# A change to a kernel

A Trainium2 kernel in raw Bass. Each change is traced through the code before it is run; then its result is given, and at the end why.

## The inputs

From the reference program:

~~~python
kernel_name = 'mk_macaron_d1_jaxref_r8_663ae5'
_drawn_inputs = setup_inputs
def setup_inputs(seed: int=0):
    np.random.seed(seed)
    _w = jnp.asarray
    def _L0_attn_setup():
        import jax, jax.numpy as jnp
        import numpy as np
        import math
        DIM_EMB = 128
        DIM_QK = 128
        DIM_V = 128
        NORM_FACT = 1.0 / math.sqrt(DIM_EMB)
        key = jax.random.key(seed)
        k0, k1, k2, k3 = jax.random.split(key, 4)
        x = jax.random.normal(k0, (4, 512, DIM_EMB), dtype=jnp.float32)
        s = 1.0 / math.sqrt(DIM_EMB)
        Wq = jax.random.uniform(k1, (DIM_QK, DIM_EMB), jnp.float32, -s, s)
        Wk = jax.random.uniform(k2, (DIM_QK, DIM_EMB), jnp.float32, -s, s)
        Wv = jax.random.uniform(k3, (DIM_V, DIM_EMB), jnp.float32, -s, s)
        return {'x': x, 'Wq': Wq, 'Wk': Wk, 'Wv': Wv}
    _L0_attn_in = _L0_attn_setup()
    def _L0_ffn_setup():
        import jax, jax.numpy as jnp
        import numpy as np
        TOP_K = 8
        key = jax.random.key(seed)
        ks = jax.random.split(key, 6)
        B, S, D, F, E = (2, 128, 128, 64, 64)
        x = jax.random.normal(ks[0], (B, S, D), dtype=jnp.float32)
        centroids = jax.random.normal(ks[1], (E, D), dtype=jnp.float32) * 0.05
        expert_biases = jnp.zeros((E,), dtype=jnp.float32)
        Ws_up = jax.random.normal(ks[2], (D, F), dtype=jnp.float32) / np.sqrt(D)
        Ws_down = jax.random.normal(ks[3], (F, D), dtype=jnp.float32) / np.sqrt(F)
        W_up = jax.random.normal(ks[4], (E, D, F), dtype=jnp.float32) / np.sqrt(D)
        W_down = jax.random.normal(ks[5], (E, F, D), dtype=jnp.float32) / np.sqrt(F)
        return {'x': x, 'centroids': centroids, 'expert_biases': expert_biases, 'Ws_up': Ws_up, 'Ws_down': Ws_down, 'W_up': W_up, 'W_down': W_down}
    _L0_ffn_in = _L0_ffn_setup()
    _d = {'L0_attn_x': _L0_attn_in['x'], 'L0_attn_Wq': _L0_attn_in['Wq'], 'L0_attn_Wk': _L0_attn_in['Wk'], 'L0_attn_Wv': _L0_attn_in['Wv'], 'L0_ffn_centroids': _L0_ffn_in['centroids'], 'L0_ffn_expert_biases': _L0_ffn_in['expert_biases'], 'L0_ffn_Ws_up': _L0_ffn_in['Ws_up'], 'L0_ffn_Ws_down': _L0_ffn_in['Ws_down'], 'L0_ffn_W_up': _L0_ffn_in['W_up'], 'L0_ffn_W_down': _L0_ffn_in['W_down']}
    _x0 = _d['L0_attn_x']
    _d['L0_attn_x'] = jax.random.normal(jax.random.fold_in(jax.random.key(seed), 1), (1, 2048, 128), dtype=_x0.dtype)
    del _x0
    return _d
def setup_inputs(seed=0):
    import zlib
    import numpy as np
    out = dict(_drawn_inputs(seed))
    spreads = {'L0_ffn_expert_biases': (0.0, 0.1)}
    factors = {}
    for name, (base, spread) in spreads.items():
        noise = np.random.default_rng([zlib.crc32(name.encode()), seed]).standard_normal(out[name].shape)
        drawn = base * np.exp(spread * noise) if base else spread * noise
        out[name] = jnp.asarray(drawn.astype(out[name].dtype))
    for name, factor in factors.items():
        out[name] = (out[name] * factor).astype(out[name].dtype)
    return out
~~~

## The kernel

This version passes the check below. Parts that the changes do not touch are left out, as marked.

~~~python
import itertools
from contextlib import ExitStack
import concourse.bass as bass
from concourse import mybir
F32 = mybir.dt.float32
F32R = mybir.dt.float32r
ALU = mybir.AluOpType
ACT = mybir.ActivationFunctionType
AX = mybir.AxisListType.X
P = 128
CH = 512
TPC = CH // P
EPS = 1e-5
TOP = 8
LAG = 4
NG, NGP = 3, 5
NH = 4
NB = 6
EARLY = 4
STORE = 30
GT = 2
# ... lines 22 to 25 left out
LOWEST = -3.4e38
TINY = 1e-15
def macaron_kernel(nc, x_d, wup_d, wdn_d, wsup_d, wsdn_d, cent_d, bias_d, wq_d, wk_d, wv_d, gates_d, out_d):
    T, D = x_d.shape
    E = cent_d.shape[1]
    F = wsup_d.shape[1]
    assert D == P and 2 * F == P and 2 * E == P and T % CH == 0
    NT = T // P
    NCH = T // CH
    PAIRS = E // 2
    UNITS = PAIRS + 1
    NQ = NT // GT
    GW = GT * P
    KB = T // CH
    NORM = 1.0 / float(D) ** 0.5
    NR = 4
    WP = 8
    PW = E * F // WP
    x_v = x_d.rearrange("(t p) d -> p t d", p=P)
    out_v = out_d.rearrange("(t p) d -> p t d", p=P)
    with ExitStack() as ctx:
        def sb(name, shape, dt=F32, stack=ctx):
            return stack.enter_context(nc.sbuf_tensor(name, shape, dt))
        def sem(name):
            return ctx.enter_context(nc.semaphore(name))
        x = sb("x", [P, NT, D])
        ident = sb("ident", [P, P])
        spread = sb("spread", [P, E], F32R)
        wup = [sb("wup_hi", [P, E * F], F32R), sb("wup_lo", [P, E * F], F32R)]
        wdn = [sb("wdn_hi", [P, PAIRS, D], F32R), sb("wdn_lo", [P, PAIRS, D], F32R)]
        early = ctx.enter_context(ExitStack())
        xnT_b = [sb("xnT_hi_b", [P, 2, CH], F32R, early)]
        xn_b, _ = sb("xn_b", [P, TPC, D], F32, early), sb("gap_b", [P, CH], F32, early)
        xnT_b.append(sb("xnT_lo_b", [P, 2, CH], F32R, early))
        biased_b, aff_b = sb("biased_b", [P, TPC, E], F32, early), sb("aff_b", [P, TPC, E], F32, early)
        early.close()
# ... lines 62 to 75 stand in the diff
        rs = sb("rs", [P, 2, 4, TPC])
        rec = sb("rec", [P, TPC, E])
        sil = sb("sil", [P, TPC, E])
        rest = sb("rest", [P, TPC, E])
        top = sb("top", [P, TPC, TOP])
        wsum = sb("wsum", [P, 2, TPC])
        cw2 = sb("cw2", [P, TPC, 2 * E])
        ffn = ctx.enter_context(ExitStack())
        sel = sb("sel", [P, EARLY, 2, F], F32R, ffn)
        gates = sb("gates", [E, CH], F32, ffn)
        wide = sb("wide", [P, NB, CH], F32, ffn)
        xnT_a = [sb("xnT_hi_a", [P, 2, CH], F32R, ffn), sb("xnT_lo_a", [P, 2, CH], F32R, ffn)]
        xn_a = sb("xn_a", [P, TPC, D], F32, ffn)
        biased_a, aff_a = sb("biased_a", [P, TPC, E], F32, ffn), sb("aff_a", [P, TPC, E], F32, ffn)
# ... lines 90 to 100 stand in the diff
        xnT, xn = [xnT_a, xnT_b], [xn_a, xn_b]
        biased, aff = [biased_a, biased_b], [aff_a, aff_b]
        pT = [sb("pT_hi", [P, 2, NT, GW], F32R), sb("pT_lo", [P, 2, NT, GW], F32R)]
        prow = sb("prow", [P, T])
        pmax = sb("pmax", [P, KB])
# ... lines 106 to 112 stand in the diff
        gate = [bank[3][:, :], bank[1][:, :]]
        yacc = [bank[0], bank[1]]
        mp, mq = bank[2], bank[3]
        tb, ob = [bank[2], bank[3]], [bank[0], bank[1]]
        s_x = [sem(f"x_in{c}") for c in range(NCH)]
        s_small, s_bias = sem("small_in"), sem("bias_in")
        s_raw = [sem(f"raw_in{i}") for i in range(NR)]
        s_out = sem("out_stored")
        s_pool = sem("pool_step")
        s_id, s_spread = sem("ident_made"), sem("spread_made")
        s_wh, s_wl = sem("small_hi_made"), sem("small_lo_made")
        s_whi = sem("weight_piece_hi")
        s_w = sem("weight_piece_split")
        s_sel = sem("sel_piece_made")
        s_gates, s_gout = sem("gates_copied"), sem("gates_stored")
        s_wide = [sem(f"gates_spread{i}") for i in range(NB)]
        s_hid, s_gate = sem("hidden_ready"), sem("gate_ready")
        s_silu, s_gated = sem("silu_done"), sem("gated_done")
        s_ghi, s_glo, s_glop = sem("gated_hi_done"), sem("gated_lo_done_dve"), sem("gated_lo_done_pool")
        s_down = sem("down_done")
        s_dve = sem("dve_step")
        p_st, p_rs, p_xn, p_xT, p_hi, p_lo = (sem("p_" + n) for n in ("stats", "rstd", "xn", "xT", "hi", "lo"))
        p_aff, p_affs, p_bias, p_max, p_sil, p_top, p_w, p_inv, p_cw, p_cwT, p_cwr = (
            sem("p_" + n) for n in ("aff", "aff_read", "biased", "max", "sil", "top", "w", "inv", "cw", "cwT", "cwT_read"))
# ... lines 137 to 151 stand in the diff
            return n * PAIRS + u
        def nth_spread(u, n):
            return n // NCH * EARLY + u - 1
# ... lines 155 to 161 left out
        def lows(U, pool):
            units = [u for u in range(UNITS) if on_pool(u) == pool]
            return U // UNITS * len(units) + sum(u <= U % UNITS for u in units)
        def wait_low(eng, U):
            pool = on_pool(U % UNITS)
# ... lines 167 to 169 left out
        def gated_at(U):
            if on_pool(U % UNITS):
                return gated[:, (lows(U, True) - 1) % NG, :]
            return hid[U % NH]
        def low_part(eng, U):
            m = P if U % UNITS else F
            eng.wait_ge(s_ghi, U + 1)
            return eng.tensor_tensor(gpart[1][0:m, U % NGP, :], gated_at(U)[0:m, :],
                                     gpart[0][0:m, U % NGP, :].bitcast(F32), ALU.subtract)
        def wait_hid_free(eng, U):
            if on_pool(U % UNITS):
                eng.wait_ge(s_gated, nth_gated(U % UNITS, U // UNITS))
# ... lines 182 to 186 left out
        block = ctx.enter_context(nc.Block())
        @block.sync
        def _(sp):
# ... lines 190 to 197 stand in the diff
            def load_piece(k):
                if k >= NR:
                    sp.wait_ge(s_w, k - NR + 1)
                src = (wup_d, wdn_d)[k % 2][:, (k // 2) * PW:(k // 2 + 1) * PW]
                sp.dma_start(raw[:, k % NR, :], src).then_inc(s_raw[k % NR], 16)
# ... lines 203 to 210 left out
            for n in range(2 * NCH):
# ... lines 212 to 214 left out
                for u in range(1, UNITS):
# ... lines 216 to 218 left out
                    if n == 0 and w > NB + EARLY:
# ... lines 220 to 223 left out
                    if w > NB:
                        sp.wait_ge(s_gated, w - NB)
                    for e in range(2):
                        sp.dma_start(wide[e * F:(e + 1) * F, slot_of(u, n), :],
                                     gates_d[n, 2 * u - 2 + e, :].partition_broadcast(F)
                                     ).then_inc(s_wide[slot_of(u, n)], 16)
            for c in range(NCH):
                sp.wait_ge(e_x, NCH + c + 1)
                sp.dma_start(out_v[:, c * TPC:(c + 1) * TPC, :], x[:, c * TPC:(c + 1) * TPC, :]).then_inc(s_out, 16)
            sp.wait_ge(s_out, 16 * NCH)
        @block.gpsimd
        def _(pool):
            steps = [0]
            def link(ins):
                steps[0] += 1
                ins.then_inc(s_pool, 1)
# ... lines 240 to 245 left out
            def piece_lo(k):
                pool.wait_ge(s_whi, k + 1)
                nc.gpsimd.tensor_tensor(piece(k, 1), raw[:, k % NR, :], piece(k, 0).bitcast(F32), ALU.subtract).then_inc(s_w, 1)
# ... lines 249 to 251 left out
                link(nc.gpsimd.tensor_tensor(rec[:, :, :], rec[:, :, :], sil[:, :, :], ALU.mult))
                nc.gpsimd.tensor_tensor(rec[:, :, :], rec[:, :, :], rest[:, :, :], ALU.mult).then_inc(p_w, 1)
            def normed_weights(n):
# ... lines 255 to 260 stand in the diff
            link(nc.gpsimd.memset(mhalf[:, :], -0.5))
            for f in range(2):
                for c in range(NCH):
# ... lines 264 to 269 left out
                    for u in range(UNITS):
                        if on_pool(u):
                            low_part(nc.gpsimd, n * UNITS + u).then_inc(s_glop, 1)
                        if n == 0 and u % 2 == 0 and PRE + u // 2 < 2 * WP:
                            piece_lo(PRE + u // 2)
                        if c + 1 < NCH:
                            if u == 3:
                                rstd(0, n + 1, p_st, p_rs)
                            if u == 18:
                                weights(n + 1)
                            if u == 21:
# ... lines 281 to 288 stand in the diff
                U = n * UNITS + u
                m = P if u else F
                act.wait_ge(s_hid, U + 1)
                dst = hid[U % NH]
                if early_unit(u, n):
                    if nth_gated(u, n) > NB:
                        act.wait_ge(s_gated, nth_gated(u, n) - NB)
                    dst = wide[:, slot_of(u, n), :]
                nc.scalar.activation(dst[0:m, :], hid[U % NH][0:m, :], ACT.Silu).then_inc(s_silu, 1)
            def hi_unit(u, n):
                U = n * UNITS + u
                m = P if u else F
                if u:
                    act.wait_ge(s_gated, nth_gated(u, n))
# ... lines 303 to 306 left out
                nc.scalar.copy(gpart[0][0:m, U % NGP, :], gated_at(U)[0:m, :]).then_inc(s_ghi, 1)
            def pro_hi(n):
                act.wait_ge(p_xT, n + 1)
                nc.scalar.copy(xnT[n // NCH][0][:, n % 2, :], mp[:, :]).then_inc(p_hi, 1)
# ... lines 311 to 313 left out
            def pro_cwT(n):
                act.wait_ge(p_cwT, n + 1)
                if n % NCH == 0:
                    nc.scalar.copy(cwT[:, :], mp[:, :]).then_inc(p_cwr, 1)
                if n:
                    act.wait_ge(s_gout, 16 * n)
                nc.scalar.copy(gates[:, :], mp[0:E, :]).then_inc(s_gates, 1)
            def epi_y(n):
                act.wait_ge(s_down, (n + 1) * UNITS)
                if n:
                    act.wait_ge(e_yT, n)
# ... lines 325 to 334 stand in the diff
            def make_sel():
# ... lines 336 to 342 stand in the diff
            for f in range(2):
                for c in range(NCH):
                    n = f * NCH + c
                    if c == 0:
                        if f == 0:
# ... lines 348 to 350 left out
                                piece_hi(k)
                            pro_sil(n)
                            for k in range(6, PRE):
# ... lines 354 to 359 stand in the diff
                            silu_unit(u, n)
                        if n == 0 and u % 2 == 0 and PRE + u // 2 < 2 * WP:
                            piece_hi(PRE + u // 2)
                        if u or c:
                            hi_unit(*((u - 1, n) if u else (UNITS - 1, n - 1)))
# ... lines 365 to 370 left out
                                pro_cwT(n + 1)
                        if c:
                            if u == 5:
# ... lines 374 to 391 stand in the diff
                            act.wait_ge(a_mx, t + 1)
                        if t:
                            act.wait_ge(a_t, KB * (t - 1) + j + 1)
                        nc.scalar.activation(prow[:, j * CH:(j + 1) * CH], lrow[:, j * CH:(j + 1) * CH], ACT.Exp,
                                             bias=nmax[:, t % 2:t % 2 + 1], accum_out=psums[:, t, j:j + 1]).then_inc(a_exp, 1)
                    def turn_hi(t, q):
                        act.wait_ge(a_t, 4 * t + q + 1)
                        if t // GT >= 2 and t % GT == 0 and q == 0:
                            act.wait_ge(a_o, t // GT - 1)
                        nc.scalar.copy(pT[0][:, t // GT % 2, 4 * q:4 * q + 4, t % GT * P:(t % GT + 1) * P],
                                       tb[q % 2][:, :].rearrange("p (k n) -> p k n", n=P)).then_inc(a_thi, 1)
                    def o_copy(g):
# ... lines 404 to 410 stand in the diff
                        exp_bank(t, 0)
                        exp_bank(t, 1)
                        turn_hi(t, 0)
                        if t % GT == 0 and t // GT >= 2:
                            o_copy(t // GT - 2)
                        exp_bank(t, 2)
                        turn_hi(t, 1)
                        exp_bank(t, 3)
# ... lines 419 to 425 stand in the diff
                    o_copy(NQ - 1)
                    for u in range(LEAD):
                        silu_unit(u, NCH)
                    pro_cwT(NCH)
        @block.vector
        def _(dve):
            steps = [0]
            def link(ins):
                steps[0] += 1
                ins.then_inc(s_dve, 1)
                dve.wait_ge(s_dve, steps[0])
            def gate_unit(u, n):
                U = n * UNITS + u
# ... lines 439 to 450 left out
                nc.vector.tensor_tensor(gated_at(U), a, b, ALU.mult).then_inc(s_gated, 1)
            def lo_unit(u, n):
                if not on_pool(u):
                    low_part(nc.vector, n * UNITS + u).then_inc(s_glo, 1)
            def raw_stats(k, c, tiles):
                for i in tiles:
                    ins = nc.vector.bn_stats(stat[:, k, i, :], x[:, c * TPC + i, :])
                return ins
            def stats(k, c, done, tiles=range(TPC)):
                link(raw_stats(k, c, tiles))
                for i in range(TPC):
                    ins = nc.vector.bn_aggr(mv[:, k, i, :], stat[:, k, i, :])
                ins.then_inc(done, 1)
            def normed(k, n, c, dst, ready, done, tiles=range(TPC)):
# ... lines 465 to 470 left out
                for i in tiles:
                    nc.vector.tensor_scalar(dst[:, i, :], x[:, c * TPC + i, :], mv[:, k, i, 0:1],
                                            rs[:, k, 3, i:i + 1], ALU.subtract, ALU.mult).then_inc(done, 1)
            def pro_lo(n):
                dve.wait_ge(p_hi, n + 1)
                hi, lo = (a[:, n % 2, :] for a in xnT[n // NCH])
                nc.vector.tensor_tensor(lo, mp[:, :], hi.bitcast(F32), ALU.subtract).then_inc(p_lo, 1)
            def bc(ap):
                return ap.unsqueeze(1).to_broadcast([P, TPC, E])
            def pro_aff(n, step):
                f = n // NCH
                ps = mp[:, 0:TPC * E].rearrange("p (t e) -> p t e", e=E)
                if step == 0:
                    dve.wait_ge(p_aff, n + 1)
                    link(nc.vector.tensor_scalar(rec[:, :, :], ps, 0.0, 2 * TINY, ALU.is_ge, ALU.mult))
                    nc.vector.scalar_tensor_tensor(out=aff[f][:, :, :], in0=ps, scalar=TINY, in1=rec[:, :, :],
                                                   op0=ALU.subtract, op1=ALU.add).then_inc(p_affs, 1)
                else:
                    nc.vector.tensor_tensor(biased[f][:, :, :], ps, bc(bias[:, :]), ALU.add).then_inc(p_bias, 1)
            def pro_top(n, step):
# ... lines 491 to 494 left out
                if step == 1:
                    dve.wait_ge(p_bias, n + 1)
                    for i in range(TPC):
                        ins = nc.vector.max(top[:, i, :], b[:, i, :])
                    ins.then_inc(p_max, 1)
                if step == 2:
                    dve.wait_ge(p_max, n + 1)
                    for i in range(TPC):
                        ins = nc.vector.match_replace(rest[:, i, :], top[:, i, :], b[:, i, :], LOWEST)
                    link(ins)
                    nc.vector.tensor_tensor(rest[:, :, :], rest[:, :, :], b[:, :, :], ALU.not_equal).then_inc(p_top, 1)
            def first_weights(n):
# ... lines 507 to 512 left out
                inv = wsum[:, 1, :].unsqueeze(2).to_broadcast([P, TPC, E])
                nc.vector.tensor_tensor(rest[:, :, :].bitcast(F32R), rec[:, :, :], inv, ALU.mult)
                link(nc.vector.tensor_tensor(cw2[:, :, 0:E], rec[:, :, :], inv, ALU.mult))
                nc.vector.tensor_tensor(cw2[:, :, E:2 * E], cw2[:, :, 0:E], rest[:, :, :], ALU.subtract).then_inc(p_cw, 1)
# ... lines 517 to 521 left out
            def epi_x(n, c):
                dve.wait_ge(e_yT, n + 1)
                nc.vector.tensor_tensor(x[:, c * TPC:(c + 1) * TPC, :], x[:, c * TPC:(c + 1) * TPC, :],
# ... lines 525 to 535 stand in the diff
            def max_bank(t, j):
                dve.wait_ge(a_l, KB * t + j + 1)
                return nc.vector.reduce_max(pmax[:, j:j + 1], lrow[:, j * CH:(j + 1) * CH], AX)
            def row_max(t):
                if t >= 2:
                    dve.wait_ge(a_exp, KB * (t - 1))
# ... lines 542 to 545 left out
            nc.vector.tensor_tensor(spread[:, :], ident[:, 0:E], ident[:, E:2 * E], ALU.add).then_inc(s_spread, 1)
            for f in range(2):
                for c in range(NCH):
                    n = f * NCH + c
                    if c == 0:
# ... lines 551 to 558 stand in the diff
                            pro_aff(n, 0)
                            pro_aff(n, 1)
# ... lines 561 to 566 stand in the diff
                            lo_unit(*((u - 1, n) if u else (UNITS - 1, n - 1)))
                        if c + 1 < NCH:
                            if u == 0:
                                if f == 0:
                                    dve.wait_ge(s_x[c + 1], 16)
# ... lines 572 to 592 left out
                        if c:
                            if u == 9:
                                epi_x(n - 1, c - 1)
                            if f == 0:
# ... lines 597 to 628 stand in the diff
                                                pT[0][at].bitcast(F32), ALU.subtract).then_inc(a_tlo, 1)
                    def inverse(g):
# ... lines 631 to 636 stand in the diff
                        for i in range(GT):
                            ins = nc.vector.scalar_tensor_tensor(
                                out=x[:, GT * g + i, :], in0=ob[g % 2][:, GW + i * P:GW + (i + 1) * P],
                                scalar=pinv[:, g % 2, i, 0:1], in1=x[:, GT * g + i, :], op0=ALU.mult, op1=ALU.add)
                        ins.then_inc(a_x, 1)
                    for t in range(NT):
                        if t == T_XT:
                            normed(0, NCH, 0, xn[1], p_rs, p_xn)
                        for j in range(KB):
# ... lines 646 to 657 stand in the diff
                            stats(0, 0, p_st)
                        if t == T_XT:
                            pro_lo(NCH)
# ... lines 661 to 663 left out
                        if t > T_AFF:
                            pro_top(NCH, t - T_AFF - 1)
                    for j in range(KB):
# ... lines 667 to 674 stand in the diff
        def _(pe):
            def product(out, a, b):
                nc.tensor.matmul(out, a[0], b[1], start=True, stop=False)
                nc.tensor.matmul(out, a[1], b[0], start=False, stop=False)
                return nc.tensor.matmul(out, a[0], b[0], start=False, stop=True)
            def up(u, n):
                U = n * UNITS + u
# ... lines 682 to 686 left out
                product(hid[U % NH][0:P if u else F, :], w, [a[:, n % 2, :] for a in xnT[n // NCH]]).then_inc(s_hid, 1)
            def spread_gate(u, n):
                if early_unit(u, n):
                    if u > 2:
                        pe.wait_ge(s_gated, nth_gated(u - 2, n))
                    if u == 1:
                        pe.wait_ge(s_sel, n // NCH + 1)
                        if n:
                            pe.wait_ge(a_tlo, 4 * NT)
                    if u == 2 and n:
                        pe.wait_ge(a_x, NQ)
                    one = sel[:, u - 1, :, :].rearrange("p e f -> p (e f)")
                    nc.tensor.matmul(gate[(u + 1) % 2], one, cwT[:, :], start=True, stop=True).then_inc(s_gate, 1)
            def down(u, n):
                U = n * UNITS + u
                m = P if u else F
                if n == 0 and u and (u - 1) % (PAIRS // WP) == 0:
                    pe.wait_ge(s_w, 2 * ((u - 1) // (PAIRS // WP)) + 2)
                if u == 0 and n % NCH >= 2:
                    pe.wait_ge(e_y, n - 1)
                wait_low(pe, U)
                w = [a[:, u - 1, :] for a in wdn] if u else [a[:, :] for a in wsdn]
                g = [a[0:m, U % NGP, :] for a in gpart]
                y = yacc[n % 2][:, :]
                nc.tensor.matmul(y, w[0], g[1], start=(u == 0), stop=False)
                nc.tensor.matmul(y, w[1], g[0], start=False, stop=False)
                nc.tensor.matmul(y, w[0], g[0], start=False, stop=(u == UNITS - 1)).then_inc(s_down, 1)
            def turn(src, ps, done):
                for i in range(TPC):
                    ins = nc.tensor.transpose(ps[:, i * P:(i + 1) * P], src[:, i * P:(i + 1) * P], ident[:, :])
                ins.then_inc(done, 1)
            def turn_tiles(src, ps, ready, n, done):
                for i in range(TPC):
                    pe.wait_ge(ready, TPC * n + i + 1)
                    ins = nc.tensor.transpose(ps[:, i * P:(i + 1) * P], src[:, i, :], ident[:, :])
                ins.then_inc(done, 1)
            def pro_xT(n):
                if n:
                    pe.wait_ge(s_gates, n)
                turn_tiles(xn[n // NCH], mp, p_xn, n, p_xT)
            def pro_aff(n):
                pe.wait_ge(p_lo, n + 1)
                for i in range(TPC):
                    ins = product(mp[:, i * E:(i + 1) * E], [a[:, n % 2, i * P:(i + 1) * P] for a in xnT[n // NCH]], cen)
                ins.then_inc(p_aff, 1)
            def pro_cw(n):
                pe.wait_ge(p_cw, n + 1)
                if n % NCH == 0:
                    turn(flat(cw2), mp, p_cwT)
                else:
                    for i in range(TPC):
                        ins = nc.tensor.transpose(mp[0:E, i * P:(i + 1) * P], cw2[:, i, 0:E], ident[:, :])
# ... lines 739 to 763 stand in the diff
                product(lrow[:, j * CH:(j + 1) * CH], [a[:, t * P:(t + 1) * P] for a in qT],
                        [a[:, j * CH:(j + 1) * CH] for a in kT]).then_inc(a_l, 1)
            pe.wait_ge(s_id, 1)
            for f in range(2):
                for c in range(NCH):
                    n = f * NCH + c
                    if n == 0:
                        pro_xT(n)
                        pe.wait_ge(s_wl, 2)
# ... lines 773 to 778 stand in the diff
                    for u in range(UNITS):
                        if c or u >= LEAD:
                            up(u, n)
                        spread_gate(u, n)
                        if u >= LAG:
                            down(u - LAG, n)
                        elif c:
                            down(UNITS - LAG + u, n - 1)
# ... lines 787 to 793 left out
                        if c:
                            if u == 8:
                                epi_yT(n - 1)
# ... lines 797 to 823 stand in the diff
                        if 4 * t + q >= 2:
                            pe.wait_ge(a_tlo, 4 * t + q - 1)
                        if q == 0 and t == T_XT:
                            pe.wait_ge(p_lo, NCH + 1)
                        if q == 0 and t == T_AFF:
                            pe.wait_ge(p_bias, NCH + 1)
                        turn(prow[:, q * CH:(q + 1) * CH], tb[q % 2], a_t)
# ... lines 831 to 837 stand in the diff
                                pe.wait_ge(a_tlo, 4 * (GT * g + GT - 1) + k // 4 + 1)
                            p = [a[:, g % 2, k, :] for a in pT]
                            o = ob[g % 2][:, 0:GW]
                            nc.tensor.matmul(o, v[0][:, k, :], p[1], start=(k == 0), stop=False)
                            nc.tensor.matmul(o, v[1][:, k, :], p[0], start=False, stop=False)
                            ins = nc.tensor.matmul(o, v[0][:, k, :], p[0], start=False, stop=(k == NT - 1))
# ... lines 844 to 855 stand in the diff
                        at = t % GT * half
                        for j, n_k in enumerate(SHARE):
                            if t:
                                turn_p(t - 1, j)
                                logits(t, j)
                            if j == KB - 1:
                                if t % GT == 1 and g >= 2:
# ... lines 863 to 872 left out
                    for j in range(KB):
                        turn_p(NT - 1, j)
                    weigh(NQ - 1, range(NT))
                    turn_o(NQ - 2)
                    for u in range(LEAD):
                        up(u, NCH)
                        if u == 1:
                            turn_o(NQ - 1)
                    pro_cw(NCH)
def kernel(L0_attn_x, L0_attn_Wq, L0_attn_Wk, L0_attn_Wv, L0_ffn_centroids, L0_ffn_expert_biases,
# ... lines 883 to 890 left out
    arrays = {
# ... lines 892 to 898 left out
        "wq": np.asarray(L0_attn_Wq).T,
        "wk": np.asarray(L0_attn_Wk).T,
        "wv": np.asarray(L0_attn_Wv).T,
# ... lines 902 to 905 left out
    gates = nc.dram_tensor("gates_dram", (2 * (b * s // CH), e, CH), F32, kind="Internal").ap()
# ... lines 907 to 910 left out
~~~

## The check

Each version is built for the chip and then run in the instruction-level simulator with its race detector on. The run must end, and the outputs must be finite and agree with the reference within bounds. A version can fail by a data race, a semaphore race, a deadlock, NaN or inf, wrong values, a read of memory that it has not written, or a refusal by the build. The simulator fills memory that was never written with NaN and refuses most reads of bytes that still belong to an earlier tile. The race detector takes semaphore waits and drains, with what follows from them, as order. Queue order serves between TensorE's matmuls and transposes, except in the row-tile case below; on another engine it does not order a compute instruction's write after an earlier compute instruction's read, whatever the distance. It also counts as data races, when nothing orders them, two engines on one PSUM bank and 32-partition quadrant, reads included; two matmuls from different row tiles of one tiling mode into one bank and quadrant; and two Pool instructions in which different Q7 cores both read or both write the same 16 partitions, the cores being counted from each operand's start partition. A wait on an engine's compute instruction covers its earlier compute instructions. Most reads of SBUF or PSUM bytes last written under another tensor's name are refused, padding included.

## Change 1, to the kernel above

~~~diff
--- before.py
+++ after.py
@@ -62,14 +62,15 @@
         qT = [sb("qT_hi", [P, T], F32R), sb("qT_lo", [P, T], F32R)]
         kT = [sb("kT_hi", [P, T], F32R), sb("kT_lo", [P, T], F32R)]
         v = [sb("v_hi", [P, NT, D], F32R), sb("v_lo", [P, NT, D], F32R)]
-        SM = E + F + 3 * D
+        SM = E + F + 2 * D
         small = [sb("small_hi", [P, SM], F32R), sb("small_lo", [P, SM], F32R)]
         wsdn = [sb("wsdn_hi", [F, D], F32R), sb("wsdn_lo", [F, D], F32R)]
         bias = sb("bias", [P, E])
         mhalf = sb("mhalf", [P, TPC])
         cen = [s[:, 0:E] for s in small]
         wsup = [s[:, E:E + F] for s in small]
-        wq, wk, wv = ([s[:, E + F + i * D:E + F + (i + 1) * D] for s in small] for i in range(3))
+        wv, wqk = ([s[:, E + F + i * D:E + F + (i + 1) * D] for s in small] for i in range(2))
+        LOADED = E + F + D
         cwT = sb("cwT", [P, CH], F32R)
         stat = sb("stat", [P, 2, TPC, 6])
         mv = sb("mv", [P, 2, TPC, 2])
@@ -90,11 +91,11 @@
         gated = sb("gated", [P, NG, CH], F32, ffn)
         with ExitStack() as first:
             raw = sb("raw", [P, NR, PW], F32, first)
-        x2T = [sb("x2T_hi", [P, CH], F32R, ffn), sb("x2T_lo", [P, CH], F32R, ffn)]
+        gap = sb("gap", [P, 2, CH], F32, ffn)
         yT = sb("yT", [P, CH], F32, ffn)
         xn2 = sb("xn2", [P, TPC, D], F32, ffn)
         with ExitStack() as first:
-            raws = sb("raws", [P, SM], F32, first)
+            raws = sb("raws", [P, E + F + 3 * D], F32, first)
             rawd = sb("rawd", [F, D], F32, first)
         gpart = [sb("gpart_hi", [P, NGP, CH], F32R, ffn), sb("gpart_lo", [P, NGP, CH], F32R, ffn)]
         ffn.close()
@@ -106,7 +107,7 @@
         nmax = sb("nmax", [P, 2])
         psums = sb("psums", [P, NT, KB])
         pinv = sb("pinv", [P, 2, GT, 2])
-        oT = sb("oT", [P, GW])
+        oT = [sb("oT_hi", [P, GW], F32R), sb("oT_lo", [P, GW], F32R)]
         bank = [ctx.enter_context(nc.psum_tensor(f"bank{i}", [P, CH], F32)) for i in range(4)]
         lrow = ctx.enter_context(nc.psum_tensor("lrow", [P, 4 * CH], F32))
         hid = [lrow[:, i * CH:(i + 1) * CH] for i in range(NH)]
@@ -137,15 +138,18 @@
         e_y, e_yT, e_x, e_st, e_rs, e_xn, e_xT, e_hi, e_lo = (
             sem("e_" + n) for n in ("y", "yT", "x", "stats", "rstd", "xn", "xT", "hi", "lo"))
         e_pr, e_prhi, e_prlo = sem("e_proj"), sem("e_proj_hi"), sem("e_proj_lo")
+        e_vhi, e_v = sem("e_value_hi"), sem("e_value_lo")
+        w_T, w_hi, w_lo, w_A, w_Ahi, w_Alo = (sem("w_" + n) for n in ("turned", "turned_hi", "turned_lo", "qk", "qk_hi", "qk_lo"))
         a_l, a_mx, a_exp, a_t, a_thi, a_tlo = (sem("a_" + n) for n in ("logits", "max", "exp", "pT", "pT_hi", "pT_lo"))
-        a_o, a_oc, a_oT, a_x = (sem("a_" + n) for n in ("o", "o_copied", "oT", "x"))
-        def proj_bank(c, k):
-            if c == NCH - 1:
-                return (lrow[:, (KB - 1) * CH:KB * CH], bank[0][:, :], bank[1][:, :])[k]
-            return (mq, bank[0], mp)[k][:, :] if c == NCH - 2 else mq[:, :]
-        def proj_parts(c, k):
-            return [(kT[h][:, c * CH:(c + 1) * CH], qT[h][:, c * CH:(c + 1) * CH],
-                     v[h][:, c * TPC:(c + 1) * TPC, :].rearrange("p t d -> p (t d)"))[k] for h in range(2)]
+        a_o, a_oc, a_ol, a_oT, a_x = (sem("a_" + n) for n in ("o", "o_hi", "o_lo", "oT", "x"))
+        wqT = [qT[h][:, 0:D] for h in range(2)]
+        wkT = [qT[h][:, D:2 * D] for h in range(2)]
+        def chunk(parts, c):
+            return [a[:, c * CH:(c + 1) * CH] for a in parts]
+        def proj_bank(c):
+            return bank[0][:, :] if c == NCH - 1 else mq[:, :]
+        def values(c, h):
+            return v[h][:, c * TPC:(c + 1) * TPC, :]
         def early_unit(u, n):
             return n % NCH == 0 and 1 <= u <= EARLY
         def nth_gated(u, n):
@@ -190,8 +194,8 @@
             def load_x(c):
                 sp.dma_start(x[:, c * TPC:(c + 1) * TPC, :], x_v[:, c * TPC:(c + 1) * TPC, :]).then_inc(s_x[c], 16)
             load_x(0)
-            for src, lo, n in ((cent_d, 0, E), (wsup_d, E, F), (wq_d, E + F, D),
-                               (wk_d, E + F + D, D), (wv_d, E + F + 2 * D, D)):
+            for src, lo, n in ((cent_d, 0, E), (wsup_d, E, F), (wv_d, E + F, D),
+                               (wq_d, LOADED, D), (wk_d, LOADED + D, D)):
                 sp.dma_start(raws[:, lo:lo + n], src).then_inc(s_small, 16)
             sp.dma_start(rawd[:, :], wsdn_d).then_inc(s_small, 16)
             sp.dma_start(bias[:, :], bias_d.partition_broadcast(P)).then_inc(s_bias, 16)
@@ -255,6 +259,11 @@
                 pool.wait_ge(p_inv, n + 1)
                 inv = wsum[:, 1, :].unsqueeze(2).to_broadcast([P, TPC, E])
                 nc.gpsimd.tensor_tensor(cw2[:, :, 0:E], rec[:, :, :], inv, ALU.mult).then_inc(p_cw, 1)
+            def value_parts(c):
+                pool.wait_ge(e_xn, TPC * (c + 1))
+                nc.gpsimd.tensor_copy(values(c, 0), xn2[:, :, :]).then_inc(e_vhi, 1)
+                pool.wait_ge(e_vhi, c + 1)
+                nc.gpsimd.tensor_tensor(values(c, 1), xn2[:, :, :], values(c, 0).bitcast(F32), ALU.subtract).then_inc(e_v, 1)
             link(nc.gpsimd.memset(ident[:, :], 0.0))
             nc.gpsimd.affine_select(out=ident[:, :], in_=ident[:, :], compare_op=ALU.not_equal, fill=1.0,
                                     base=0, pattern=[[-1, P]], channel_multiplier=1).then_inc(s_id, 1)
@@ -281,8 +290,11 @@
                                 normed_weights(n + 1)
                         if f == 0 and c and u == 14:
                             rstd(1, c - 1, e_st, e_rs)
+                        if f == 0 and c and u == 18:
+                            value_parts(c - 1)
                 if f == 0:
                     rstd(1, NCH - 1, e_st, e_rs)
+                    value_parts(NCH - 1)
         @block.scalar
         def _(act):
             def silu_unit(u, n):
@@ -325,10 +337,16 @@
                 nc.scalar.mul(yT[:, :], yacc[n % 2][:, :], 0.5).then_inc(e_y, 1)
             def epi_hi(c):
                 act.wait_ge(e_xT, c + 1)
-                nc.scalar.copy(x2T[0][:, :], mq[:, :]).then_inc(e_hi, 1)
-            def epi_proj_hi(c, k):
-                act.wait_ge(e_pr, 3 * c + k + 1)
-                nc.scalar.copy(proj_parts(c, k)[0], proj_bank(c, k)).then_inc(e_prhi, 1)
+                nc.scalar.copy(chunk(kT, c)[0], mq[:, :]).then_inc(e_hi, 1)
+            def epi_proj_hi(c):
+                act.wait_ge(e_pr, c + 1)
+                nc.scalar.copy(chunk(qT, c)[0], proj_bank(c)).then_inc(e_prhi, 1)
+            def turned_hi():
+                act.wait_ge(w_T, 1)
+                nc.scalar.copy(qT[0][:, 0:2 * D], mq[:, 0:2 * D]).then_inc(w_hi, 1)
+            def qk_hi():
+                act.wait_ge(w_A, 1)
+                nc.scalar.copy(wqk[0], mq[:, 2 * D:3 * D]).then_inc(w_Ahi, 1)
             def piece_hi(k):
                 act.wait_ge(s_raw[k % NR], 16 * (k // NR + 1))
                 nc.scalar.copy(piece(k, 0), raw[:, k % NR, :]).then_inc(s_whi, 1)
@@ -336,7 +354,7 @@
                 cols = spread[:, 0:2 * EARLY].bitcast(F32).rearrange("p (i e) -> p i e", e=2)
                 nc.scalar.copy(sel[:, :, :, :], cols.unsqueeze(3).to_broadcast([P, EARLY, 2, F])).then_inc(s_sel, 1)
             act.wait_ge(s_small, 16 * 6)
-            nc.scalar.copy(small[0][:, :], raws[:, :]).then_inc(s_wh, 1)
+            nc.scalar.copy(small[0][:, 0:LOADED], raws[:, 0:LOADED]).then_inc(s_wh, 1)
             nc.scalar.copy(wsdn[0][:, :], rawd[:, :]).then_inc(s_wh, 1)
             act.wait_ge(s_spread, 1)
             make_sel()
@@ -354,6 +372,7 @@
                                 piece_hi(k)
                             for u in range(LEAD):
                                 silu_unit(u, n)
+                            turned_hi()
                             pro_cwT(n)
                     for u in range(UNITS):
                         if c or u >= LEAD:
@@ -374,18 +393,15 @@
                                 epi_y(n - 1)
                             if f == 0 and u == 21:
                                 epi_hi(c - 1)
-                            if f == 0 and u in (25, 29, 32)[:1 if c == NCH - 1 else 3]:
-                                epi_proj_hi(c - 1, (25, 29, 32).index(u))
+                            if f == 0 and u == 25:
+                                epi_proj_hi(c - 1)
+                        if n == 0 and u == 6:
+                            qk_hi()
                     if c == NCH - 1:
                         hi_unit(UNITS - 1, n)
-                        if f == 0:
-                            epi_proj_hi(c - 1, 1)
                         epi_y(n)
                         if f == 0:
-                            epi_proj_hi(c - 1, 2)
                             epi_hi(c)
-                            epi_proj_hi(c, 0)
-                            epi_proj_hi(c, 1)
                 if f == 0:
                     def exp_bank(t, j):
                         if j == 0:
@@ -404,7 +420,7 @@
                         act.wait_ge(a_o, g + 1)
                         if g:
                             act.wait_ge(a_oT, g)
-                        nc.scalar.copy(oT[:, :], ob[g % 2][:, 0:GW]).then_inc(a_oc, 1)
+                        nc.scalar.copy(oT[0][:, :], ob[g % 2][:, 0:GW]).then_inc(a_oc, 1)
                     for t in range(NT):
                         if t == T_XT:
                             pro_hi(NCH)
@@ -419,7 +435,7 @@
                         turn_hi(t, 2)
                         turn_hi(t, 3)
                         if t == 0:
-                            epi_proj_hi(NCH - 1, 2)
+                            epi_proj_hi(NCH - 1)
                     pro_sil(NCH)
                     o_copy(NQ - 2)
                     make_sel()
@@ -525,11 +541,18 @@
                                         mq[:, :].rearrange("p (t d) -> p t d", d=D), ALU.add).then_inc(e_x, 1)
             def epi_lo(c):
                 dve.wait_ge(e_hi, c + 1)
-                nc.vector.tensor_tensor(x2T[1][:, :], mq[:, :], x2T[0][:, :].bitcast(F32), ALU.subtract).then_inc(e_lo, 1)
-            def epi_proj_lo(c, k):
-                dve.wait_ge(e_prhi, 3 * c + k + 1)
-                dst = proj_parts(c, k)
-                nc.vector.tensor_tensor(dst[1], proj_bank(c, k), dst[0].bitcast(F32), ALU.subtract).then_inc(e_prlo, 1)
+                hi, lo = chunk(kT, c)
+                nc.vector.tensor_tensor(lo, mq[:, :], hi.bitcast(F32), ALU.subtract).then_inc(e_lo, 1)
+            def epi_proj_lo(c):
+                dve.wait_ge(e_prhi, c + 1)
+                hi, lo = chunk(qT, c)
+                nc.vector.tensor_tensor(lo, proj_bank(c), hi.bitcast(F32), ALU.subtract).then_inc(e_prlo, 1)
+            def turned_lo():
+                dve.wait_ge(w_hi, 1)
+                nc.vector.tensor_tensor(qT[1][:, 0:2 * D], mq[:, 0:2 * D], qT[0][:, 0:2 * D].bitcast(F32), ALU.subtract).then_inc(w_lo, 1)
+            def qk_lo():
+                dve.wait_ge(w_Ahi, 1)
+                nc.vector.tensor_tensor(wqk[1], mq[:, 2 * D:3 * D], wqk[0].bitcast(F32), ALU.subtract).then_inc(w_Alo, 1)
             def epi_stats(c):
                 dve.wait_ge(e_x, c + 1)
                 stats(1, c, e_st)
@@ -551,8 +574,8 @@
                         if f == 0:
                             normed(0, n, 0, xn[f], p_rs, p_xn)
                             dve.wait_ge(s_wh, 2)
-                            for parts, whole in ((small, raws), (wsdn, rawd)):
-                                nc.vector.tensor_tensor(parts[1][:, :], whole[:, :], parts[0][:, :].bitcast(F32),
+                            for parts, whole, n_in in ((small, raws, LOADED), (wsdn, rawd, D)):
+                                nc.vector.tensor_tensor(parts[1][:, 0:n_in], whole[:, 0:n_in], parts[0][:, 0:n_in].bitcast(F32),
                                                         ALU.subtract).then_inc(s_wl, 1)
                             dve.wait_ge(s_bias, 16)
                             pro_lo(n)
@@ -561,6 +584,7 @@
                             for step in range(3):
                                 pro_top(n, step)
                             first_weights(n)
+                            turned_lo()
                     for u in range(UNITS):
                         gate_unit(u, n)
                         if u or c:
@@ -597,32 +621,34 @@
                                 if u == 10:
                                     epi_stats(c - 1)
                                 if u == 16:
+                                    if c > 1:
+                                        dve.wait_ge(e_v, c - 1)
                                     normed(1, c - 1, c - 1, xn2, e_rs, e_xn, (0, 1))
                                 if u == 17:
                                     normed(1, c - 1, c - 1, xn2, e_rs, e_xn, (2, 3))
                                 if u == 21:
                                     epi_lo(c - 1)
-                                if u in (25, 29, 32)[:1 if c == NCH - 1 else 3]:
-                                    epi_proj_lo(c - 1, (25, 29, 32).index(u))
+                                if u == 25:
+                                    epi_proj_lo(c - 1)
+                        if n == 0 and u == 7:
+                            qk_lo()
                     if c == NCH - 1:
                         lo_unit(UNITS - 1, n)
-                        if f == 0:
-                            epi_proj_lo(c - 1, 1)
                         epi_x(n, c)
                         if f == 0:
                             epi_stats(c)
                             max_bank(0, 0)
                             max_bank(0, 1)
+                            dve.wait_ge(e_v, c)
                             normed(1, c, c, xn2, e_rs, e_xn)
                             max_bank(0, 2)
-                            epi_proj_lo(c - 1, 2)
                             epi_lo(c)
-                            epi_proj_lo(c, 0)
-                            epi_proj_lo(c, 1)
                             link(max_bank(0, KB - 1))
                             row_max(0)
                 if f == 0:
                     def turn_lo(t, q):
+                        if t == 0 and q == 0:
+                            dve.wait_ge(e_v, NCH)
                         dve.wait_ge(a_thi, 4 * t + q + 1)
                         at = (slice(None), t // GT % 2, slice(4 * q, 4 * q + 4), slice(t % GT * P, (t % GT + 1) * P))
                         nc.vector.tensor_tensor(pT[1][at], tb[q % 2][:, :].rearrange("p (k n) -> p k n", n=P),
@@ -631,6 +657,11 @@
                         link(nc.vector.tensor_reduce(pinv[:, g % 2, :, 0], psums[:, GT * g:GT * (g + 1), :], AX, ALU.add))
                         link(nc.vector.reciprocal(pinv[:, g % 2, :, 1], pinv[:, g % 2, :, 0]))
                         link(nc.vector.tensor_scalar(pinv[:, g % 2, :, 0], pinv[:, g % 2, :, 1], NORM, None, ALU.mult))
+                    def lo_o(g):
+                        dve.wait_ge(a_oc, g + 1)
+                        if g:
+                            dve.wait_ge(a_oT, g)
+                        nc.vector.tensor_tensor(oT[1][:, :], ob[g % 2][:, 0:GW], oT[0][:, :].bitcast(F32), ALU.subtract).then_inc(a_ol, 1)
                     def add_o(g):
                         dve.wait_ge(a_oT, g + 1)
                         inverse(g)
@@ -646,12 +677,14 @@
                             if t and j < KB - 1:
                                 turn_lo(t - 1, j)
                                 max_bank(t, j)
+                                if t % GT == 0 and t // GT >= 2 and j == 1:
+                                    lo_o(t // GT - 2)
                         if t:
                             link(max_bank(t, KB - 1))
                             row_max(t)
                             turn_lo(t - 1, KB - 1)
                         if t == 1:
-                            epi_proj_lo(NCH - 1, 2)
+                            epi_proj_lo(NCH - 1)
                         if t % GT == 1 and t // GT >= 2:
                             add_o(t // GT - 2)
                         if t == T_XT - 2:
@@ -667,8 +700,10 @@
                         turn_lo(NT - 1, j)
                         if j == 1:
                             pro_top(NCH, 2)
+                    lo_o(NQ - 2)
                     first_weights(NCH)
                     add_o(NQ - 2)
+                    lo_o(NQ - 1)
                     add_o(NQ - 1)
                     dve.wait_ge(a_x, NQ)
         @block.tensor
@@ -739,25 +774,25 @@
                     ins.then_inc(p_cwT, 1)
             def epi_yT(n):
                 pe.wait_ge(e_y, n + 1)
-                if 0 < n <= NCH:
-                    pe.wait_ge(e_prlo, 3 * n - 2 if n == NCH - 1 else 3 * n)
-                elif n:
+                if n == 0:
+                    pe.wait_ge(w_Alo, 1)
+                elif n < NCH:
+                    pe.wait_ge(e_prlo, n)
+                else:
                     pe.wait_ge(e_x, n)
                 turn(yT, mq, e_yT)
             def epi_xT(c):
                 turn_tiles(xn2, mq, e_xn, c, e_xT)
-            def epi_proj(c, k):
-                if k == 0:
-                    pe.wait_ge(e_lo, c + 1)
-                elif c < NCH - 2:
-                    pe.wait_ge(e_prlo, 3 * c + k)
-                out = proj_bank(c, k)
-                if k < 2:
-                    ins = product(out, (wk, wq)[k], [a[:, :] for a in x2T])
-                else:
-                    for i in range(TPC):
-                        ins = product(out[:, i * D:(i + 1) * D], [a[:, i * P:(i + 1) * P] for a in x2T], wv)
-                ins.then_inc(e_pr, 1)
+            def epi_proj(c):
+                pe.wait_ge(e_lo, c + 1)
+                product(proj_bank(c), wqk, chunk(kT, c)).then_inc(e_pr, 1)
+            def turn_weights():
+                for i in range(2):
+                    ins = nc.tensor.transpose(mq[:, i * D:(i + 1) * D], raws[:, LOADED + i * D:LOADED + (i + 1) * D], ident[:, :])
+                ins.then_inc(w_T, 1)
+            def qk_weights():
+                pe.wait_ge(w_lo, 1)
+                product(mq[:, 2 * D:3 * D], wqT, wkT).then_inc(w_A, 1)
             def logits(t, j):
                 if t:
                     pe.wait_ge(a_exp, KB * (t - 1) + j + 1)
@@ -773,6 +808,7 @@
                         pro_aff(n)
                         for u in range(LEAD):
                             up(u, n)
+                        turn_weights()
                         pro_cw(n)
                     if c == 0:
                         pe.wait_ge(p_cwr, f + 1)
@@ -797,27 +833,25 @@
                             if f == 0:
                                 if u == 20:
                                     epi_xT(c - 1)
-                                if u in (24, 28, 31)[:1 if c == NCH - 1 else 3]:
-                                    epi_proj(c - 1, (24, 28, 31).index(u))
+                                if u == 24:
+                                    epi_proj(c - 1)
+                        if n == 0 and u == 5:
+                            qk_weights()
                     if c == NCH - 1:
                         for u in range(UNITS - LAG, UNITS):
                             down(u, n)
-                            if f == 0 and u == UNITS - LAG:
-                                epi_proj(c - 1, 1)
                         if f == 0:
-                            pe.wait_ge(e_prlo, 3 * c - 2)
+                            pe.wait_ge(e_prlo, 1)
+                            pe.wait_ge(e_lo, c)
                             logits(0, 0)
                             logits(0, 1)
                         epi_yT(n)
                         if f == 0:
                             logits(0, 2)
-                            epi_proj(c - 1, 2)
                             epi_xT(c)
-                            epi_proj(c, 0)
-                            epi_proj(c, 1)
-                            pe.wait_ge(e_prlo, 3 * c + 1)
+                            pe.wait_ge(e_lo, c + 1)
                             logits(0, KB - 1)
-                            epi_proj(c, 2)
+                            epi_proj(c)
                 if f == 0:
                     def turn_p(t, q):
                         pe.wait_ge(a_exp, KB * t + q + 1)
@@ -831,7 +865,8 @@
                     def weigh(g, ks):
                         for k in ks:
                             if k == 0 and g == 0:
-                                pe.wait_ge(e_prlo, 3 * NCH)
+                                pe.wait_ge(e_prlo, NCH)
+                                pe.wait_ge(e_v, NCH)
                             if k == 0 and g >= 2:
                                 pe.wait_ge(a_x, g - 1)
                             if k % 4 == 0:
@@ -844,12 +879,12 @@
                             if k == NT - 1:
                                 ins.then_inc(a_o, 1)
                     def turn_o(g):
-                        pe.wait_ge(a_oc, g + 1)
+                        pe.wait_ge(a_ol, g + 1)
                         for i in range(GT):
-                            ins = nc.tensor.transpose(ob[g % 2][:, GW + i * P:GW + (i + 1) * P],
-                                                      oT[:, i * P:(i + 1) * P], ident[:, :])
+                            ins = product(ob[g % 2][:, GW + i * D:GW + (i + 1) * D],
+                                          [a[:, i * P:(i + 1) * P] for a in oT], wv)
                         ins.then_inc(a_oT, 1)
-                    pe.wait_ge(e_prlo, 3 * NCH - 3)
+                    pe.wait_ge(e_prlo, NCH - 1)
                     half = NT // GT
                     for t in range(NT):
                         g = t // GT
~~~

### Trace

1. Hunks in order.
- `small` shrinks to E+F+2D columns. `wqk` is new and `LOADED` = 256.
- `gap` replaces `x2T`, `raws` keeps 512 columns, and `oT` becomes a hi/lo pair.
- Semaphores `e_vhi`, `e_v`, `w_*` and `a_ol` are new. `wqT`/`wkT` are scratch in `qT[h][:, 0:256]`. `proj_bank(c)` is `bank[0]` for the last chunk and `mq` otherwise.
- SP: the load order of wv, wq and wk changes, still into `raws`.
- Pool: `value_parts` copies and splits `xn2` into `v`.
- ACT: `epi_hi` writes `kT`, one `epi_proj_hi` remains, and `turned_hi` and `qk_hi` are new. The split of `small` is limited to 0:LOADED.
- DVE: `turned_lo`, `qk_lo`, `lo_o` and waits on `e_v` are new. The projection lows shrink to one per chunk.
- PE: `turn_weights` and `qk_weights` write `mq`. There is one projection per chunk, and `turn_o` becomes a product with `wv`.

2. Is the algebra kept? `wq_d` holds Wq.T, so its transpose in `wqT` is Wq. `product(mq[...], wqT, wkT)` gives Wq^T Wk = A. `qT` becomes A^T x and `kT` becomes x, so a logit is x_t^T A x_j, which equals q_t·k_j. The output is (sum p x) times `wv`, with tokens on partitions. `product(ob..., oT slice, wv)` gives that layout directly, so the removed transpose is accounted for. Closed.

3. Space per partition. `small` loses 2*512 bytes and `oT` gains 1024. `gap` has the 4096 bytes that `x2T` had. The total does not grow.

4. Does `raws` survive until `turn_weights`? It shares its bytes with slot 0 of `gpart_hi`, first written by ACT in `hi_unit(0, 0)`, called at u = 1. ACT has by then run `turned_hi()` with `act.wait_ge(w_T, 1)`, so the PE read is over. The DMA writes are ordered by `act.wait_ge(s_small, 16 * 6)` (six transfers) and then `pe.wait_ge(s_wl, 2)`. Closed.

5. Who uses `mq` after `turn_weights`? `mq = bank[3]`, and `gate = [bank[3][:, :], bank[1][:, :]]` uses the same bank. First trips for n = 0:
- PE: `up` for u < LEAD, `turn_weights()` writing bank 3 columns 0:256 (w_T = 1), `pro_cw(0)`, `pe.wait_ge(p_cwr, 1)`, then the unit loop.
- ACT: `turned_hi()` reads bank 3 (w_hi = 1), then `pro_cwT(0)` gives p_cwr = 1.
- DVE: `first_weights(0)` gives p_cw = 1. `turned_lo()` then waits for w_hi and reads `mq[:, 0:2 * D]` (w_lo = 1).
- PE at u = 1: `early_unit(1, 0)` is true and `gate[(1 + 1) % 2]` is `gate[0]`, which is bank 3. The matmul writes all 512 columns.

6. What orders DVE's `turned_lo` before that matmul? The p_cwr wait covers ACT through `pro_cwT(0)`, including the `turned_hi` read. DVE's matching read comes after w_hi, on another engine. The p_cw wait in `pro_cw(0)` covers DVE only through `first_weights(0)`, and `turned_lo` follows it. In `spread_gate(1, 0)`, the wait `if u > 2` does not apply, `s_sel` comes from ACT's early `make_sel()`, and `if n:` is false. `down` starts only at u = 4.

7. Could a left-out line close it? Lines 682 to 686 lie inside `up`. `up` is skipped at u = 0 and 1 if LEAD is at least 2, which the tail's `if u == 1` inside `for u in range(LEAD)` suggests. For units 0 and 1 no hid slot needs freeing, since NH = 4. Weight-piece waits concern `s_w`, whose printed increment is in Pool's `piece_lo`. Lines 787 to 793 sit in the unit loop. A chunk-1 step there could cover `turned_lo` only by waiting on later DVE work. The printed `rstd(0, n + 1, p_st, p_rs)` runs on Pool at u = 3, so chunk 1's normed tiles come too late for PE's u = 0. The only printed PE wait on `w_lo` is `pe.wait_ge(w_lo, 1)` in `qk_weights`, called at u = 5.

8. Consequence of steps 5 to 7: PE may write bank 3 while DVE reads it, or before. ACT's p_cwr is released by p_cwT and DVE's read by w_hi, and neither waits for the other, so either can come first. The bytes overlap, and so do the bank and all quadrants. The Trainium skill's page on PSUM says that a TensorE write against a VectorE access of one bank and quadrant is a collision, and that the hardware does not arbitrate.

9. Second place: `qk_weights` at u = 5 writes `mq[:, 2 * D:3 * D]`. Unit 3's gate was put in `gate[(3 + 1) % 2]`, again bank 3, for DVE's `gate_unit(3, 0)` to consume. By u = 5, PE's `spread_gate(4, 0)` has waited for unit 2's gated result. `down(1, 0)` waits for unit 1's low part: on DVE that follows `gate_unit(2, 0)`, and on Pool it follows unit 1's hi copy. `up(5, 0)` reuses `hid[1]`, which also concerns unit 1. None of these reaches `gate_unit(3, 0)`. The body of `gate_unit` is left out, but its gate operand for early units is what `s_gate` signals. This looks like another unordered write, with the value of unit 3's gate at stake in 128 columns.

10. Is the `qT` scratch safe? `epi_proj_hi(0)` overwrites columns 0:512 after e_pr = 1. PE's `qk_weights` lies earlier in its program, and a wait on an engine's compute instruction covers its earlier compute instructions. The first `epi_yT(0)` overwrites `mq` after `pe.wait_ge(w_Alo, 1)`, which follows both readers of A. Closed.

11. `xn2` and `v`. Pool's split waits for e_xn = 4(c+1) and e_vhi = c+1. DVE's next `normed` waits for e_v = c-1 in the loop, when c is 2 or 3, and for e_v = 3 after it. `pT` reuses the freed ffn bytes. Before `gap` lie 2048 + 2048 + 12288 + 8192 + 2048 + 2048 + 6144 = 34816 bytes, past `pT_hi`'s 32768. `xn2` is therefore under `pT_lo`, whose first write waits for e_v = 4. Closed.

12. `oT` pair. `lo_o(g)` waits for a_oc = g+1, and `turn_o(g)` waits for a_ol = g+1. ACT's next copy waits for a_oT = g, after PE's reads and hence DVE's. Every wait has an earlier producer, so no cycle appears here.

13. Ranking. The first fault met is the bank 3 write by `spread_gate(1, 0)` against DVE's `turned_lo` read, which no printed wait orders. The `qk_weights` write against unit 3's gate comes later. Wrong values could follow, but the missing order should be reported first, so a data race is forecast.

Verdict before the run: it fails with a data race (chance of passing: 6 in 100).

### Result

The version failed with a data race.

~~~text
PsumBankConflict: PSUM bank conflict (core 0): PE WRITE(bank3) and the earlier DVE READ(bank3) both use PSUM bank 3, partitions 0-31, and nothing orders them: the earlier instruction is DVE instruction #41 and engine PE is only synchronized with DVE instructions through #40.
Prior Instruction I-3188 : DVE TensorTensor wait:S[w_turned_hi]>=1 out=[dt.float32r@qT_lo_set:[[2048, 128], [1, 256]]] in=[dt.float32@bank3_set:[[512, 128], [1, 256]], dt.float32@qT_hi_set:[[2048, 128], [1, 256]]] op=AluOpType.subtract  update:S[w_turned_lo]++1
Current Instruction I-5209 :  PE Matmult wait:S[sel_piece_made]>=1 out=[dt.float32@bank3_set:[[512, 128], [1, 512]]] in=[dt.float32r@cwT_set:[[512, 128], [1, 512]], dt.float32r@sel_set:[[512, 128], [1, 128]]] start_tensor_calc=True stop_tensor_calc=True tile_size=(128, 128) tile_position=(0, 0)  update:S[gate_ready]++1
~~~

## Trying a fix

Steps 5 to 7 found it: PE I-5209 writes bank 3 while DVE #41, I-3188, may still read; PE knows DVE through #40 only. The gate needs w_lo. Step 9's write needs unit 3's s_gated. Against step 12, lo_o(0) blocks turn_lo(3, 2), which o_copy(0) needs.

~~~diff
--- before.py
+++ after.py
@@ -678,5 +678,5 @@
                                 turn_lo(t - 1, j)
                                 max_bank(t, j)
-                                if t % GT == 0 and t // GT >= 2 and j == 1:
+                                if t % GT == 1 and t // GT >= 2 and j == 1:
                                     lo_o(t // GT - 2)
                         if t:
@@ -729,4 +729,6 @@
                         if n:
                             pe.wait_ge(a_tlo, 4 * NT)
+                        else:
+                            pe.wait_ge(w_lo, 1)
                     if u == 2 and n:
                         pe.wait_ge(a_x, NQ)
@@ -793,4 +795,5 @@
             def qk_weights():
                 pe.wait_ge(w_lo, 1)
+                pe.wait_ge(s_gated, nth_gated(3, 0))
                 product(mq[:, 2 * D:3 * D], wqT, wkT).then_inc(w_A, 1)
             def logits(t, j):
~~~

Both bank 3 writes now follow DVE's reads, whose producers precede the new waits. At odd t, turn_lo(t - 1, 1) already follows o_copy, so lo_o no longer holds up turn_p(t - 1, 0); it still precedes add_o, and the groups remain 0 to 5 before the tail. Space is unchanged. The left-out place of turn_o, likely the last bank of odd t, and untested values in the new product remain risks; a pass is likely. Chance of passing: 84 in 100.

The patched version passed the check.

The run confirms that the three edits together pass; no hunk ran alone, so the `qk_weights` wait and the move of `lo_o` are not proven singly, and the patched version was not run on a chip. The waits are real order, so the patch cures the fault. PE now holds the first gate for `turned_lo()`, and the weight product for unit 3's gated result. The forecast's place of `turn_o` is a guess at left-out lines.

## Why change 1 failed

The deciding rule is that two engines on one PSUM bank and quadrant need an order between them. It comes from the check and the Trainium skill's PSUM page.

The original kernel had no weight scratch in bank 3, so no such read stood before the first gate.

The second fault has its own rule: a wait needs a producer that does not itself depend on a later step of the waiting engine. For `lo_o(0)` at t = 4 the chain is longer than one wait. ACT's `o_copy(0)` follows `turn_hi(4, 0)`, which waits for PE's `turn_p(4, 0)`, and that waits for a_tlo = 15, from `turn_lo(3, 2)`, behind `lo_o(0)` on DVE.

A chip can be harmed by the bank 3 fault too: overlapping accesses raise the collision error and can corrupt the read, and even without overlap in time the gate may replace the weights before DVE reads them.

The trace in hindsight. Steps 5 to 8 decided the race. Step 7's `LEAD` and the unseen lines in `up` were inference; the message settles that nothing there orders the read.

Step 12 is false: "no cycle appears here". The printed waits close a cycle through `lo_o(0)` at t = 4, a deadlock that the first fault hid and that was never run by itself. The patched version calls `lo_o(0)` at t = 5, j = 1, after `turn_lo(4, 1)`, and so after `o_copy(0)`.

Step 9's second race was not shown by a run either, and it rests in part on left-out lines: the body of `gate_unit` and lines 787 to 793 of PE's loop. The patched version orders that write with `pe.wait_ge(s_gated, nth_gated(3, 0))`.

To carry over. When scratch is put in a PSUM bank, list every alias of that bank and check that its next writer waits for the last reader on each engine. Accesses by two engines to one bank and quadrant need an order even where the bytes differ or both only read. When a wait is added on one engine, check that its producer does not need, through any chain of waits, a later step of that engine.
